# A change to a kernel

A Trainium2 kernel in raw Bass. Each change is traced through the code before it is run; then its result is given, and at the end why.

## The inputs

The reference program's inputs, by name, type and shape:

~~~text
x: float32 [16, 128, 512]
ctx_2048: float32 [16, 128, 512]
L0_attn_gamma: float32 [512]
L0_attn_Wq: float32 [512, 2048]
L0_attn_Wkv: float32 [512, 256]
L0_attn_Wo: float32 [2048, 512]
L0_xattn_w_in: float32 [384, 128]
L0_xattn_b_in: float32 [384]
L0_xattn_w_out: float32 [128, 128]
L0_xattn_b_out: float32 [128]
L0_xattn_w_ct: float32 [128, 128]
L0_xattn_b_ct: float32 [128]
L0_ffn_gate_w: float32 [2816, 512]
L0_ffn_down_w: float32 [512, 1408]
L0_ffn_gate_norm_w: float32 [512]
L0_ffn_down_norm_w: float32 [1408]
~~~

## The kernel

This version passes the check below. Parts that the changes do not touch are left out, as marked.

~~~python
import numpy as np
from contextlib import ExitStack
import concourse.bass as bass
from concourse import mybir
F32 = mybir.dt.float32
F32R = mybir.dt.float32r
BF16 = mybir.dt.bfloat16
ALU = mybir.AluOpType
ACT = mybir.ActivationFunctionType
AX = mybir.AxisListType
P = 128
B = 16
D = 512
KD = D // P
EPS = 1e-5
BIG = 1e30
H = 16
DH = 128
NG = 2
G = B // NG
HG = 4
U = H // HG
F = 1408
KF = F // P
def done(i, per, n, start=0):
    return i * per + n + 1 + start
def free(i, per, n):
    return i * per + n + 1
NQ = H * DH
PIECES = [(0, i * F, (i + 1) * F) for i in range(2 * KD)] + [(1, a * D, min(a + 3, KF) * D) for a in range(0, KF, 3)]
# ... lines 31 to 34 left out
def load_piece(sp, dram, n, to):
    i, lo, hi = PIECES[n]
    if i == 0:
        k, at = divmod(lo, 2 * F)
        return sp.dma_start(to[:, 0:hi - lo], dram["gateT"][k * P:(k + 1) * P, at:at + hi - lo])
    src = dram["downT"][lo // D * P:hi // D * P, :].rearrange("(k p) n -> p k n", p=P)
    return sp.dma_start(to[:, 0:hi - lo].rearrange("p (k n) -> p k n", n=D), src)
def norm_scales(nc, t, again, ctx):
    pool_done = ctx.enter_context(nc.semaphore("pool_done"))
    dve_done = ctx.enter_context(nc.semaphore("dve_done"))
    mv_done = ctx.enter_context(nc.semaphore("mv_done"))
    mean, var = t["mv"][:, :, 0], t["mv"][:, :, 1]
    half = t["half"][:, 0:1].to_broadcast([P, B])
    def gpsimd_part(pool):
        pool.wait_ge(dve_done, 1)
        pool.tensor_tensor(t["r1"][:, :], t["ve"][:, :], half, ALU.pow).then_inc(pool_done, 1)
        if again:
            pool.wait_ge(dve_done, 4)
            pool.tensor_tensor(t["r2"][:, :], t["ve"][:, :], half, ALU.pow).then_inc(pool_done, 1)
    def vector_part(dve, meanwhile=(lambda: None, lambda: None)):
# ... lines 55 to 57 left out
        dve.tensor_scalar(t["ve"][:, :], var, EPS, None, ALU.add).then_inc(dve_done, 1)
        meanwhile[0]()
        dve.wait_ge(pool_done, 1)
        if again:
            dve.tensor_tensor(t["r2"][:, :], t["r1"][:, :], t["r1"][:, :], ALU.mult).then_inc(dve_done, 1)
            dve.wait_ge(dve_done, 2)
            dve.tensor_tensor(t["r3"][:, :], t["r2"][:, :], var, ALU.mult).then_inc(dve_done, 1)
            dve.wait_ge(dve_done, 3)
            dve.tensor_scalar(t["ve"][:, :], t["r3"][:, :], EPS, None, ALU.add).then_inc(dve_done, 1)
            meanwhile[1]()
            dve.wait_ge(pool_done, 2)
            dve.tensor_tensor(t["scale"][:, :], t["r1"][:, :], t["r2"][:, :], ALU.mult).then_inc(dve_done, 1)
            dve.wait_ge(dve_done, 5)
        else:
            dve.tensor_copy(t["scale"][:, :], t["r1"][:, :]).then_inc(dve_done, 1)
            dve.wait_ge(dve_done, 2)
# ... lines 74 to 156 stand in the diff
    PAIRS = H // 2
# ... lines 158 to 163 stand in the diff
            return ctx.enter_context(nc.sbuf_tensor(f"a_{name}", shape, dt))
        def sem(name):
            return ctx.enter_context(nc.semaphore(f"a_{name}"))
        def bank(name):
            return ctx.enter_context(nc.psum_tensor(name, [P, 512], F32))
# ... lines 169 to 171 left out
        Yb = [bank(f"Yb{i}") for i in range(2)]
        xh = sb("xh", [P, NG, D], F32)
        xTh = sb("xTh", [P, KD, TK], F32R)
        xTl = sb("xTl", [P, KD, TK], F32R)
# ... lines 176 to 182 left out
        turned = sb("turned", [P, 512], F32)
        rmax = sb("rmax", [P, 16], F32)
# ... lines 185 to 196 stand in the diff
        xT_hi, v_hi = sem("xT_hi"), sem("v_hi")
        rot_parts, rot_ready, qh_ready, ql_ready = sem("rot_parts"), sem("rot_ready"), sem("qh_ready"), sem("ql_ready")
        s_full, s_shifted = sem("s_full"), sem("s_shifted")
        rmax_ready, mparts_ready, negm_ready = sem("rmax_ready"), sem("mparts_ready"), sem("negm_ready")
# ... lines 201 to 207 stand in the diff
            return not isinstance(g, int) or 0 <= g < G
        def before(g, s, k):
            return (g, s - k) if s >= k else (g - 1, s - k + STEPS)
# ... lines 211 to 221 left out
        def pairs_at(g, par, s):
            own = [(g, par, s + 3)] if s + 3 < PAIRS else []
# ... lines 224 to 232 stand in the diff
        def rbuf(par, r):
            return rot[(par * ROTS + r) % 2]
# ... lines 235 to 242 left out
        @block.tensor
        def _(pe):
            pe.sem_inc(s_shifted, SH0)
# ... lines 246 to 251 stand in the diff
                    for k in range(KD):
                        mm = pe.transpose(qbank(par, j)[:, k * P:(k + 1) * P], xh[:, j, k * P:(k + 1) * P], t["ident"][:, :])
                    mm.then_inc(q_full, 1)
            def project(out, w_hi, w_lo):
                for k in range(KD):
                    pe.matmul(out, w_hi(k), xTh[:, k, :], start=(k == 0), stop=False)
                    pe.matmul(out, w_hi(k), xTl[:, k, :], start=False, stop=False)
# ... lines 259 to 285 stand in the diff
                cols = slice(j * P, (j + 1) * P)
                pe.matmul(out, t["ident_b"][:, :], t["causal"][:, None, :].to_broadcast([P, HG, P]),
                          start=True, stop=False)
                pe.matmul(out, kh[par][:, cols], qh[u % 2][:, :, cols], start=False, stop=False)
# ... lines 290 to 295 stand in the diff
            def values(g, par, s):
                cols = slice(s % NG * P, (s % NG + 1) * P)
                pe.wait_ge(pl_ready, done(g, STEPS, s))
                pe.wait_ge(oN_ready, free(g, STEPS, s))
                pe.wait_ge(rl_ready, free(g, STEPS, s))
                pe.matmul(Lb[:, :], t["onesR"][:, :], ph[:, :], start=True, stop=False)
                pe.matmul(Lb[:, :], t["onesR"][:, :], pl[:, :], start=False, stop=True)
                pe.matmul(Ob[:, :], vh[par][:, cols], ph[:, :], start=True, stop=False)
                pe.matmul(Ob[:, :], vh[par][:, cols], pl[:, :], start=False, stop=False)
# ... lines 305 to 315 stand in the diff
                if real(pg):
                    shift(pg, ps)
# ... lines 318 to 323 left out
                late = s == STEPS - 3
                if real(pg) and not late:
# ... lines 326 to 333 stand in the diff
                if s == STEPS - 3 and real(g + 1):
                    keys_values(g + 1, 1 - par)
            groups(pe, step)
        @block.scalar
        def _(act):
# ... lines 339 to 344 stand in the diff
                act.activation(pr[:, :], Sb[s % 2][:, :], ACT.Exp, scale=DH ** -0.5).then_inc(pr_ready, 1)
                act.wait_ge(pr_ready, done(g, STEPS, s, PR0))
                act.activation(ph[:, :], pr[:, :], ACT.Copy).then_inc(ph_ready, 1)
            def reciprocals(g, s):
# ... lines 349 to 351 left out
                act.wait_ge(oN_ready, free(g, STEPS, s))
                act.activation(rl[:, :], Lb[:, :], ACT.Exp, scale=-1.0).then_inc(rl_ready, 1)
            def rotated_high(g, par, r):
                act.wait_ge(rot_ready, done(g, ROTS, r))
# ... lines 356 to 361 stand in the diff
                    for j in range(NG):
                        act.wait_ge(q_full, done(g + 1, USES, j))
                        act.activation(xTh[:, :, j * P:(j + 1) * P],
                                       qbank(1 - par, j)[:, :].rearrange("p (k c) -> p k c", k=KD), ACT.Copy).then_inc(xT_hi, 1)
                if s == STEPS - 2 and real(g + 1):
                    act.wait_ge(rot_parts, done(g + 1, 2 * ROTS + 1, 2))
                    act.activation(vh[1 - par][:, :], qbank(1 - par, KV)[:, TK:2 * TK], ACT.Copy).then_inc(v_hi, 1)
# ... lines 369 to 376 stand in the diff
                    act.activation(w_stage[:, 0:hi - lo], w_stage[:, 0:hi - lo], ACT.Abs,
                                   accum_out=t["w_part"][:, n:n + 1]).then_inc(w_summed, 1)
# ... lines 379 to 401 stand in the diff
                    pool.tensor_tensor(
                        Dg[0:32, :].rearrange("p (c i) -> p c i", i=32),
                        t["ident"][0:32, None, 0:32].to_broadcast([32, 16, 32]),
# ... lines 405 to 412 stand in the diff
            dve.sem_inc(q_free, QF0)
# ... lines 414 to 419 stand in the diff
                bank = qbank(par, n)
# ... lines 421 to 425 left out
                def product(dst, lo, hi, to, table, signal=rot_parts):
                    dve.tensor_tensor(dst[to:to + hi - lo, 0:width].rearrange("p (j c) -> p j c", c=P),
                                      bank[lo:hi, 0:width].rearrange("p (j c) -> p j c", c=P),
                                      t[table][lo:hi, None, :].to_broadcast([hi - lo, tokens, P]),
                                      ALU.mult).then_inc(signal, 1)
# ... lines 431 to 449 left out
            def normalise(g, s):
                dve.wait_ge(rl_ready, done(g, STEPS, s, RL0))
                dve.wait_ge(y_full, free(g, STEPS, s))
                dve.tensor_tensor(oN[:, s % 2, :], Ob[:, :], rl[:, :], ALU.mult).then_inc(oN_ready, 1)
            def add_to_x(g, s):
                dve.wait_ge(y_full, done(g, STEPS, s, Y0))
                if s >= NG:
                    dve.wait_ge(x_new, done(g, STEPS, s - NG, X0))
                xb = t["X"][:, bass.ds(g * NG + s % NG, 1), :].rearrange("p a d -> p (a d)")
                dve.tensor_tensor(xb, xb, Yb[s % 2][:, :], ALU.add).then_inc(x_new, 1)
            def statistics(group):
                dve.wait_ge(x_new, done(group, STEPS, STEPS - 1, X0))
# ... lines 462 to 468 stand in the diff
                if s == STEPS - 2 and real(g + 1):
                    dve.wait_ge(v_hi, done(g + 1, 1, 0))
                    dve.tensor_tensor(vl[1 - par][:, :], qbank(1 - par, KV)[:, TK:2 * TK], vh[1 - par][:, :].bitcast(F32),
                                      ALU.subtract).then_inc(q_free, 1)
# ... lines 473 to 499 stand in the diff
BAND = 64
TS = 64
NT = D // TS
PAIRS = XH // 2
WIN = 3 * TS
# ... lines 505 to 517 left out
def setup_cross(nc, t, dram):
    with ExitStack() as ctx:
        w_in = ctx.enter_context(nc.semaphore("w_in"))
        folded = ctx.enter_context(nc.semaphore("folded"))
        norm_gpsimd, norm_vector = norm_scales(nc, t, False, ctx)
# ... lines 523 to 525 left out
        block = ctx.enter_context(nc.Block())
# ... lines 527 to 530 left out
        def _(act):
            act.dma_start(band[:, :], dram["band"]).then_inc(band_in, 16)
            act.wait_ge(band_in, 16)
            act.activation(t["band"][:, :], band[:, :], ACT.Copy)
        @block.sync
        def _(sp):
            for name in names:
                sp.dma_start(t[name][:, :], dram[name]).then_inc(w_in, 16)
            sp.wait_ge(w_in, 16 * len(names))
        @block.tensor
        def _(pe):
            pe.wait_ge(w_in, 16 * len(names))
            pe.matmul(bv_out[:, 0:1], t["wout"][:, :], t["bv"][:, :], start=True, stop=True)
            pe.wait_ge(w_sized, 2)
            pe.matmul(bv_out[:, 2:4], t["ones"][:, :], w_size[:, :], start=True, stop=True).then_inc(folded, 1)
        @block.gpsimd
        def _(pool):
            norm_gpsimd(pool)
        @block.vector
        def _(dve):
            for i, first, last in ((0, 0, GATES), (1, GATES, len(PIECES))):
                dve.tensor_reduce(w_size[:, i:i + 1], t["w_part"][:, first:last], AX.X, ALU.add).then_inc(w_sized, 1)
            norm_vector(dve, (lambda: dve.memset(t["Vw"][1][:, :, :], 1.0),))
            dve.memset(t["Vw"][0][:, :, :], 1.0)
            dve.memset(t["mx"][:, :, :], 0.0)
            dve.wait_ge(w_in, 16 * len(names))
            dve.wait_ge(folded, 1)
            dve.tensor_tensor(t["bo"][:, :], bv_out[:, 0:1], t["bout"][:, :], ALU.add)
            for i in range(2):
                dve.tensor_scalar(w_mean[:, i:i + 1], bv_out[:, 2 + i:3 + i], 1.0 / (P * WIDTHS[i]), EPS, ALU.mult, ALU.max).then_inc(w_meant, 1)
            dve.wait_ge(w_meant, 2)
            dve.reciprocal(t["w_inv"][:, :], w_mean[:, :])
            dve.tensor_scalar(t["wf"][:, :], w_mean[:, :], 1.0 / 127.0, None, ALU.mult)
def real(b):
    return not isinstance(b, int) or 0 <= b < B
def cross(nc, t, dram):
    with ExitStack() as ctx:
        def sb(name, shape, dt):
            return ctx.enter_context(nc.sbuf_tensor(f"x_{name}", shape, dt))
        def sem(name):
            return ctx.enter_context(nc.semaphore(f"x_{name}"))
# ... lines 572 to 584 left out
        oN = sb("oN", [P, D], F32)
# ... lines 586 to 588 left out
        parts = {"q": nc.dram_tensor("q_parts", (3, P, D), BF16, kind="Internal").ap(),
                 "k": nc.dram_tensor("k_parts", (3, P, D), BF16, kind="Internal").ap()}
# ... lines 591 to 601 left out
        oU_scaled, oN_ready = sem("oU_scaled"), sem("oN_ready")
# ... lines 603 to 605 left out
        block = ctx.enter_context(nc.Block())
# ... lines 607 to 653 left out
            def project(b, half):
                wait(pe, x1_ready, b + 1)
                wait(pe, (q_rest, k_rest)[half], b)
                return pe.matmul(XY[:, half, :], t["wqk"][:, half * P:(half + 1) * P], x1[b % 2][:, :], start=True, stop=True)
# ... lines 658 to 776 left out
                pool.tensor_tensor(m3[half][:, 1, :], mr[half][:, :], t["ones"][0:32, 0:TS], ALU.mult).then_inc(m_mid, 1)
# ... lines 778 to 811 left out
            def keep(name, src, b, done_sem, read, runs, kept):
                wait(sp, read, runs * b)
                wait(sp, done_sem, b + 1)
                sp.dma_start(parts[name].rearrange("j p t -> p j t"), src[:, :, :]).then_inc(kept, 16)
# ... lines 816 to 849 left out
                dve.tensor_scalar(x1[b % 2][:, :], t["X"][:, b, :], t["scale"][:, b:b + 1], t["shift"][:, b:b + 1],
                                  ALU.mult, ALU.add).then_inc(x1_ready, 1)
# ... lines 852 to 903 left out
                            dve.scalar_tensor_tensor(out=t["X"][:, b - 3, :], in0=Ab[:, :], scalar=t["bct"][:, 0:1], in1=t["X"][:, b - 3, :],
                                                     op0=ALU.add, op1=ALU.add).then_inc(x_new, 1)
# ... lines 906 to 945 left out
        norm_gpsimd, norm_vector = norm_scales(nc, t, True, ctx)
        block = ctx.enter_context(nc.Block())
        @block.sync
        def _(sp):
            sp.dma_start(t["g1"][:, :], dram["g1"].rearrange("(a n) -> a n", a=1).to_broadcast([P, D])).then_inc(rows_in, 16)
            sp.dma_start(t["g2"][:, :], dram["g2"].rearrange("(a n) -> a n", a=1).to_broadcast([P, F])).then_inc(rows_in, 16)
            sp.wait_ge(rows_in, 32)
        @block.gpsimd
        def _(pool):
            norm_gpsimd(pool)
        @block.vector
        def _(dve):
            norm_vector(dve)
def ffn(nc, t, out):
    H0 = 2
    with ExitStack() as ctx:
        def sb(name, shape, dt):
            return ctx.enter_context(nc.sbuf_tensor(f"f_{name}", shape, dt))
        def sem(name):
            return ctx.enter_context(nc.semaphore(f"f_{name}"))
# ... lines 966 to 969 left out
        Yb = ctx.enter_context(nc.psum_tensor("Yf", [P, 512], F32))
# ... lines 971 to 998 left out
        y_full, x_done, out_done = sem("y_full"), sem("x_done"), sem("out_done")
        block = ctx.enter_context(nc.Block())
# ... lines 1001 to 1101 left out
                    pool.tensor_tensor(rms[:, :], hms[:, :], t["half"][:, :], ALU.pow).then_inc(rms_ready, 1)
# ... lines 1103 to 1113 left out
        def _(sp):
            with sp.Fori(0, B) as b:
                sp.wait_ge(x_done, b + 1)
                sp.dma_start(out[bass.ds(b, 1), :, :].rearrange("a t d -> t (a d)"),
                             t["X"][:, bass.ds(b, 1), :].rearrange("p a d -> p (a d)")).then_inc(out_done, 16)
            sp.wait_ge(out_done, 16 * B)
        @block.vector
        def _(dve):
# ... lines 1122 to 1127 left out
                dve.tensor_scalar(xn[:, :], row("X", b), t["scale"][:, bass.ds(b, 1)], t["shift"][:, bass.ds(b, 1)],
                                  ALU.mult, ALU.add).then_inc(xn_ready, 1)
# ... lines 1130 to 1152 left out
            def hidden(b, par, c):
                lo, hi = CHUNKS[c]
# ... lines 1155 to 1164 left out
            def hidden_maximum(b, c):
                lo, hi = CHUNKS[c]
# ... lines 1167 to 1222 left out
def program(nc, dram, out):
    with ExitStack() as ctx:
        def sb(name, shape, dt):
            return ctx.enter_context(nc.sbuf_tensor(name, shape, dt))
        t = {
            "X": sb("X", [P, B, D], F32),
            "ident": sb("ident", [P, P], F32), "ident_b": sb("ident_b", [P, P], BF16),
            "ones": sb("ones", [P, P], F32),
# ... lines 1231 to 1237 stand in the diff
        with ExitStack() as own:
            def sa(name, shape, dt):
                t[name] = own.enter_context(nc.sbuf_tensor(name, shape, dt))
            sa("cos", [P, P], F32)
            sa("onesR", [P, P], F32R)
            sa("Dg", [P, 512], F32R)
            sa("sinS", [P, P], F32)
# ... lines 1245 to 1255 stand in the diff
        t["gateQ"] = weights.enter_context(nc.sbuf_tensor("gateQ", [P, KD * 2 * F], BF16))
        t["downQ"] = weights.enter_context(nc.sbuf_tensor("downQ", [P, KF * D], BF16))
        t["wf"] = weights.enter_context(nc.sbuf_tensor("wf", [P, 2], F32))
        with ExitStack() as own:
            def sa(name, shape, dt):
                t[name] = own.enter_context(nc.sbuf_tensor(name, shape, dt))
# ... lines 1262 to 1273 left out
            t["Vw"] = [own.enter_context(nc.sbuf_tensor(f"Vw{i}", [P, NT, P], F32)) for i in range(2)]
# ... lines 1275 to 1278 left out
        with ExitStack() as own:
            def sa(name, shape, dt):
                t[name] = own.enter_context(nc.sbuf_tensor(name, shape, dt))
# ... lines 1282 to 1285 left out
def constants():
    inv = (1.0 / 10000.0 ** (np.arange(0, DH, 2, dtype=np.float32) / np.float32(DH))).astype(np.float32)
    angle = np.arange(P, dtype=np.float32)[None, :] * inv[:, None]
    cos, sin = np.cos(angle), np.sin(angle)
# ... lines 1290 to 1300 left out
def cross_layout(w_in, b_in, w_out, b_out, w_ct, b_ct):
    cols = (np.arange(XD)[:, None] + np.arange(XH)[None, :] * XD).reshape(-1)
    cols = np.concatenate([cols, P + cols])
    w_in, w_out = np.asarray(w_in), np.asarray(w_out)
    b_in, b_out, b_ct = np.asarray(b_in), np.asarray(b_out), np.asarray(b_ct)
    heads = np.array([[slot_of(p, hh) for p in range(PAIRS)] for hh in range(2)])
# ... lines 1307 to 1309 left out
    half = np.arange(P) // XD % 2
# ... lines 1311 to 1318 left out
def kernel(**inputs):
# ... lines 1320 to 1326 left out
    dram = {name[3:]: nc.dram_tensor(name, a.shape, mybir.dt.from_np(a.dtype), kind="ExternalInput").ap()
# ... lines 1328 to 1332 left out
~~~

## The check

Each version is built for the chip and then run in the instruction-level simulator with its race detector on. The run must end, and the outputs must be finite and agree with the reference within bounds. A version can fail by a data race, a semaphore race, a deadlock, NaN or inf, wrong values, a read of memory that it has not written, or a refusal by the build. The simulator fills memory that was never written with NaN and refuses most reads of bytes that still belong to an earlier tile.

## Change 1, to the kernel above

~~~diff
--- before.py
+++ after.py
@@ -74,83 +74,10 @@
         dve.scalar_tensor_tensor(out=t["shift"][:, :], in0=mean, scalar=-1.0, in1=t["scale"][:, :],
                                  op0=ALU.mult, op1=ALU.mult)
     return gpsimd_part, vector_part
-def setup_attention(nc, t, dram):
-    with ExitStack() as ctx:
-        def sem(name):
-            return ctx.enter_context(nc.semaphore(name))
-        QUARTER = B // 4
-        x_in = [sem(f"x_in{i}") for i in range(4)]
-        consts_in = sem("consts_in")
-        gamma_in = sem("gamma_in")
-        wq_in = [sem(f"wq_in{k}") for k in range(KD)]
-        wkv_in = sem("wkv_in")
-        hi_done = sem("hi_done")
-        const_set = sem("const_set")
-        stage = ctx.enter_context(nc.sbuf_tensor("stage", [P, KD * NQ], F32))
-        causal = ctx.enter_context(nc.sbuf_tensor("causal_f32", [P, P], F32))
-        wkv = ctx.enter_context(nc.sbuf_tensor("wkv", [P, KD, 2 * DH], F32))
-        stats_done = sem("stats_done")
-        norm_gpsimd, norm_vector = norm_scales(nc, t, True, ctx)
-        block = ctx.enter_context(nc.Block())
-        names = ("ident", "cos", "sinS")
-        @block.sync
-        def _(sp):
-            for i in range(4):
-                b = i * QUARTER
-                sp.dma_start(t["X"][:, b:b + QUARTER, :], dram["x"][b:b + QUARTER].rearrange("b t d -> t b d")).then_inc(x_in[i], 16)
-            for k in range(1, KD, 2):
-                sp.dma_start(stage[:, k * NQ:(k + 1) * NQ], dram["Wq"][k * P:(k + 1) * P, :]).then_inc(wq_in[k], 16)
-        @block.gpsimd
-        def _(pool):
-            with nc.allow_non_contiguous_dma(reason="512 numbers, once"):
-                pool.dma_start(t["gamma"][:, :], dram["gamma"].rearrange("(k p) -> p k", p=P)).then_inc(gamma_in, 16)
-            pool.dma_start(wkv[:, :, :], dram["Wkv"].rearrange("(k p) n -> p k n", p=P)).then_inc(wkv_in, 16)
-            for k in range(0, KD, 2):
-                pool.dma_start(stage[:, k * NQ:(k + 1) * NQ], dram["Wq"][k * P:(k + 1) * P, :]).then_inc(wq_in[k], 16)
-            for name in names:
-                pool.dma_start(t[name][:, :], dram[name]).then_inc(consts_in, 16)
-            pool.dma_start(causal[:, :], dram["causal"]).then_inc(consts_in, 16)
-            pool.memset(t["half"][:, :], -0.5).then_inc(const_set, 1)
-            pool.memset(t["Dg"][:, :].bitcast(F32), 0.0).then_inc(const_set, 1)
-            pool.wait_ge(const_set, 2)
-            norm_gpsimd(pool)
-        @block.scalar
-        def _(act):
-            act.wait_ge(gamma_in, 16)
-            act.wait_ge(wkv_in, 16)
-            for k in range(KD):
-                act.activation(t["WkvH"][:, k, :], wkv[:, k, :], ACT.Copy, scale=t["gamma"][:, k:k + 1]).then_inc(hi_done, 1)
-            for k in range(KD):
-                act.wait_ge(wq_in[k], 16)
-                act.activation(t["WqH"][:, k, :], stage[:, k * NQ:(k + 1) * NQ], ACT.Copy,
-                               scale=t["gamma"][:, k:k + 1]).then_inc(hi_done, 1)
-            act.wait_ge(consts_in, (len(names) + 1) * 16)
-            act.activation(t["ident_b"][:, :], t["ident"][:, :], ACT.Copy)
-            act.activation(t["causal"][:, :], causal[:, :], ACT.Copy)
-            act.dma_start(t["Wo"][:, :, :], dram["Wo"].rearrange("(h p) n -> p h n", p=P)).then_inc(t["wo_in"], 16)
-        @block.vector
-        def _(dve):
-            dve.memset(t["ones"][:, :], 1.0).then_inc(t["ones_set"], 1)
-            dve.wait_ge(t["ones_set"], 1)
-            dve.tensor_copy(t["onesR"][:, :], t["ones"][:, :])
-            dve.wait_ge(gamma_in, 16)
-            dve.wait_ge(wkv_in, 16)
-            for k in range(KD):
-                dve.wait_ge(hi_done, k + 1)
-                dve.scalar_tensor_tensor(out=t["WkvL"][:, k, :], in0=wkv[:, k, :], scalar=t["gamma"][:, k:k + 1],
-                                         in1=t["WkvH"][:, k, :].bitcast(F32), op0=ALU.mult, op1=ALU.subtract)
-            for b in range(B):
-                dve.wait_ge(x_in[b // QUARTER], 16)
-                dve.bn_stats(t["stats"][:, b, :], t["X"][:, b, :]).then_inc(stats_done, 1)
-            dve.wait_ge(stats_done, B)
-            def low_parts(first):
-                for k in (first, first + 1):
-                    dve.wait_ge(wq_in[k], 16)
-                    dve.wait_ge(hi_done, KD + k + 1)
-                    dve.scalar_tensor_tensor(out=t["WqL"][:, k, :], in0=stage[:, k * NQ:(k + 1) * NQ],
-                                             scalar=t["gamma"][:, k:k + 1], in1=t["WqH"][:, k, :].bitcast(F32),
-                                             op0=ALU.mult, op1=ALU.subtract)
-            norm_vector(dve, (lambda: low_parts(0), lambda: low_parts(2)))
+def plain_and_rounded(nc, ctx, name, shape):
+    with nc.sbuf_tensor(f"{name}_plain", shape, F32) as plain:
+        pass
+    return plain, ctx.enter_context(nc.sbuf_tensor(name, shape, F32R))
 def attention(nc, t, dram):
     STEPS = U * NG
     TK = NG * P
@@ -158,6 +85,8 @@
     KV = NG
     USES = NG + 1 + PAIRS
     ROTS = 1 + PAIRS
+    X_RUNS = ((0, NG), (NG, B // 2), (B // 2, B))
+    SUMMED_FIRST = len(PIECES) - STEPS
     QF0, QL0, SH0, PR0, OL0, RL0, ON0, Y0, X0, DG0 = 2, 2, 1, 2, 1, 1, 1, 2, 2, 1
     with ExitStack() as ctx:
         def sb(name, shape, dt):
@@ -185,12 +114,31 @@
         mparts = sb("mparts", [32, 4, 16], F32)
         negm = sb("negm", [32, 16], F32)
         Dg = t["Dg"]
-        pr = sb("pr", [P, 512], F32)
+        def two(name, shape):
+            return plain_and_rounded(nc, ctx, f"a_{name}", shape)
+        pr, pl = two("pr", [P, 512])
         ph = sb("ph", [P, 512], F32R)
-        pl = sb("pl", [P, 512], F32R)
         rl = sb("rl", [P, 512], F32)
-        oN = sb("oN", [P, 2, 512], F32)
+        oN, oL = two("oN", [P, 2, 512])
+        oH = sb("oH", [P, 2, 512], F32R)
+        causal = sb("causal", [P, P], F32)
         w_stage = sb("w_stage", [P, WIDEST], F32)
+        WqH, WqL, WkvH, WkvL = t["WqH"], t["WqL"], t["WkvH"], t["WkvL"]
+        Wq, Wkv = t["Wq"], t["Wkv"]
+        WoH = [sb(f"WoH{i}", [P, HG, D], F32R) for i in range(2)]
+        WoLp, WoL = zip(*(two(f"WoL{i}", [P, HG, D]) for i in range(2)))
+        wo_parts = nc.dram_tensor("wo_parts", (U, 2, P, HG * D), F32, kind="Internal").ap()
+        x_in = [sem(f"x_in{i}") for i in range(len(X_RUNS))]
+        gamma_in, consts_in, masks_in = sem("gamma_in"), sem("consts_in"), sem("masks_in")
+        wkv_in, wq_in = sem("wkv_in"), [sem(f"wq_in{c}") for c in range(U)]
+        const_set, onesR_set, masks_ready = sem("const_set"), sem("onesR_set"), sem("masks_ready")
+        kv_high, kv_low = sem("kv_high"), sem("kv_low")
+        wq0_high, wq0_low = sem("wq0_high"), sem("wq0_low")
+        wq_scaled, wq_high, wq_low = sem("wq_scaled"), sem("wq_high"), sem("wq_low")
+        stats_done, mv_done, norm_step, pow_done = sem("stats_done"), sem("mv_done"), sem("norm_step"), sem("pow_done")
+        shift_done = sem("shift_done")
+        wo_raw, wo_in = [sem(f"wo_raw{i}") for i in range(2)], [sem(f"wo_in{i}") for i in range(2)]
+        wo_high, wo_low, wo_kept = sem("wo_high"), sem("wo_low"), [sem(f"wo_kept{u}") for u in range(U)]
         w_in, w_summed = sem("w_in"), sem("w_summed")
         xh_ready = sem("xh_ready")
         q_full, q_free = sem("q_full"), sem("q_free")
@@ -201,7 +149,7 @@
         dg_ready = sem("dg_ready")
         pr_ready, ph_ready, pl_ready, ol_full = sem("pr_ready"), sem("ph_ready"), sem("pl_ready"), sem("ol_full")
         lnl_ready, rl_ready = sem("lnl_ready"), sem("rl_ready")
-        oN_ready = sem("oN_ready")
+        oN_ready, oH_ready, oL_ready = sem("oN_ready"), sem("oH_ready"), sem("oL_ready")
         y_full, x_new = sem("y_full"), sem("x_new")
         block = ctx.enter_context(nc.Block())
         def real(g):
@@ -224,9 +172,10 @@
             following = {STEPS - 2: [0, 1], STEPS - 1: [2]}.get(s, [])
             return [p for p in own + [(g + 1, 1 - par, m) for m in following] if real(p[0])]
         def summed_at(g, s):
-            first = len(PIECES) // 2
-            if isinstance(g, int) and g in (0, G - 1) and s < first:
-                return [s + (first if g else 0)]
+            if isinstance(g, int) and g == 0 and 3 <= s < 3 + SUMMED_FIRST:
+                return [s - 3]
+            if isinstance(g, int) and g == G - 1:
+                return [SUMMED_FIRST + s]
             return []
         def qbank(par, n):
             return Qb[(par * USES + n) % 2]
@@ -246,6 +195,8 @@
             pe.sem_inc(ol_full, OL0)
             pe.sem_inc(y_full, Y0)
             def transposes(g, par):
+                if isinstance(g, int) and g == 0:
+                    pe.wait_ge(consts_in, 16 * 3)
                 for j in range(NG):
                     pe.wait_ge(xh_ready, done(g, NG, j))
                     pe.wait_ge(q_free, free(g, USES, j))
@@ -259,27 +210,36 @@
                     mm = pe.matmul(out, w_lo(k), xTh[:, k, :], start=False, stop=(k == KD - 1))
                 return mm
             def keys_values(g, par):
+                if isinstance(g, int) and g == 0:
+                    pe.wait_ge(kv_low, KD)
                 pe.wait_ge(q_free, done(g, USES, NG - 1, QF0))
                 bank = qbank(par, KV)
-                project(bank[:, 0:TK], lambda k: t["WkvH"][:, k, 0:DH], lambda k: t["WkvL"][:, k, 0:DH])
+                project(bank[:, 0:TK], lambda k: WkvH[:, k, 0:DH], lambda k: WkvL[:, k, 0:DH])
                 for j in range(NG):
                     out = bank[:, TK + j * P:TK + (j + 1) * P]
                     cols = slice(j * P, (j + 1) * P)
                     for k in range(KD):
-                        pe.matmul(out, xTh[:, k, cols], t["WkvH"][:, k, DH:], start=(k == 0), stop=False)
-                        pe.matmul(out, xTh[:, k, cols], t["WkvL"][:, k, DH:], start=False, stop=False)
-                        mm = pe.matmul(out, xTl[:, k, cols], t["WkvH"][:, k, DH:], start=False, stop=(k == KD - 1))
+                        pe.matmul(out, xTh[:, k, cols], WkvH[:, k, DH:], start=(k == 0), stop=False)
+                        pe.matmul(out, xTh[:, k, cols], WkvL[:, k, DH:], start=False, stop=False)
+                        mm = pe.matmul(out, xTl[:, k, cols], WkvH[:, k, DH:], start=False, stop=(k == KD - 1))
                 mm.then_inc(q_full, 1)
             def project_pair(g, par, m):
                 n = NG + 1 + m
+                if isinstance(g, int) and g == 0:
+                    if m < 2:
+                        pe.wait_ge(wq0_low, KD)
+                    else:
+                        pe.wait_ge(wq_low, m - 1)
                 pe.wait_ge(q_free, free(g, USES, n))
                 for i in range(2):
                     cols = slice((2 * m + i) * DH, (2 * m + i + 1) * DH)
-                    mm = project(qbank(par, n)[:, i * TK:(i + 1) * TK], lambda k: t["WqH"][:, k, cols],
-                                 lambda k: t["WqL"][:, k, cols])
+                    mm = project(qbank(par, n)[:, i * TK:(i + 1) * TK], lambda k: WqH[:, k, cols],
+                                 lambda k: WqL[:, k, cols])
                 mm.then_inc(q_full, 1)
             def scores(g, par, s):
                 u, j = divmod(s, NG)
+                if isinstance(g, int) and (g, s) == (0, 0):
+                    pe.wait_ge(masks_ready, 2)
                 pe.wait_ge(ql_ready, done(g, ROTS, 2 * u + 2, QL0))
                 pe.wait_ge(pr_ready, free(g, STEPS, s))
                 out = Sb[s % 2][:, :]
@@ -290,6 +250,8 @@
                 pe.matmul(out, kh[par][:, cols], ql[u % 2][:, :, cols], start=False, stop=False)
                 pe.matmul(out, kl[par][:, cols], qh[u % 2][:, :, cols], start=False, stop=True).then_inc(s_full, 1)
             def shift(g, s):
+                if isinstance(g, int) and (g, s) == (0, 0):
+                    pe.wait_ge(onesR_set, 1)
                 pe.wait_ge(dg_ready, done(g, STEPS, s, DG0))
                 pe.matmul(Sb[s % 2][:, :], t["onesR"][:, :], Dg[:, :],
                           start=False, stop=True, skip_group_check=True).then_inc(s_shifted, 1)
@@ -305,11 +267,17 @@
                 pe.matmul(Ob[:, :], vl[par][:, cols], ph[:, :], start=False, stop=True).then_inc(ol_full, 1)
             def out_projection(g, s):
                 u = s // NG
-                pe.wait_ge(oN_ready, done(g, STEPS, s, ON0))
+                pe.wait_ge(oL_ready, done(g, STEPS, s))
+                if isinstance(g, int) and g == 0:
+                    pe.wait_ge(wo_low, HG * (u + 1))
+                else:
+                    pe.wait_ge(wo_in[u % 2], (g - 1) * (32 * U // 2) + 32 * (u // 2 + 1))
                 pe.wait_ge(x_new, free(g, STEPS, s))
                 for i in range(HG):
-                    mm = pe.matmul(Yb[s % 2][:, :], oN[:, s % 2, i * P:(i + 1) * P], t["Wo"][:, HG * u + i, :],
-                                   start=(i == 0), stop=(i == HG - 1))
+                    high, low = oH[:, s % 2, i * P:(i + 1) * P], oL[:, s % 2, i * P:(i + 1) * P]
+                    pe.matmul(Yb[s % 2][:, :], high, WoH[u % 2][:, i, :], start=(i == 0), stop=False)
+                    pe.matmul(Yb[s % 2][:, :], high, WoL[u % 2][:, i, :], start=False, stop=False)
+                    mm = pe.matmul(Yb[s % 2][:, :], low, WoH[u % 2][:, i, :], start=False, stop=(i == HG - 1))
                 mm.then_inc(y_full, 1)
             def step(g, par, s):
                 pg, ps = before(g, s, 1)
@@ -326,8 +294,6 @@
                     values(pg, par if s >= 1 else 1 - par, ps)
                 og, os = before(g, s, 2)
                 if real(og):
-                    if isinstance(og, int) and (og, os) == (0, 0):
-                        pe.wait_ge(t["wo_in"], 16)
                     out_projection(og, os)
                 if real(pg) and late:
                     values(pg, par, ps)
@@ -339,6 +305,38 @@
             act.preload_act_table_set("natural_log_exp_and_others")
             act.sem_inc(pr_ready, PR0)
             act.sem_inc(rl_ready, RL0)
+            with nc.allow_non_contiguous_dma(reason="512 numbers, once"):
+                act.dma_start(t["gamma"][:, :], dram["gamma"].rearrange("(k p) -> p k", p=P)).then_inc(gamma_in, 16)
+            def key_weights_high():
+                act.wait_ge(gamma_in, 16)
+                act.wait_ge(wkv_in, 16)
+                for k in range(KD):
+                    act.activation(WkvH[:, k, :], Wkv[:, k, :], ACT.Copy,
+                                   scale=t["gamma"][:, k:k + 1]).then_inc(kv_high, 1)
+            def first_query_weights_high():
+                act.wait_ge(wq_in[0], 16)
+                for k in range(KD):
+                    act.activation(WqH[:, k, 0:D], Wq[:, k, 0:D], ACT.Copy,
+                                   scale=t["gamma"][:, k:k + 1]).then_inc(wq0_high, 1)
+            def query_weights_high(m):
+                act.wait_ge(wq_in[m // 2], 16)
+                cols = slice(m * TK, (m + 1) * TK)
+                for k in range(KD):
+                    act.activation(Wq[:, k, cols], Wq[:, k, cols], ACT.Copy,
+                                   scale=t["gamma"][:, k:k + 1]).then_inc(wq_scaled, 1)
+                act.wait_ge(wq_scaled, KD * (m - 1))
+                act.activation(WqH[:, :, cols], Wq[:, :, cols], ACT.Copy).then_inc(wq_high, 1)
+            def masks():
+                act.wait_ge(consts_in, 16 * 3)
+                act.wait_ge(masks_in, 16)
+                act.activation(t["ident_b"][:, :], t["ident"][:, :], ACT.Copy).then_inc(masks_ready, 1)
+                act.activation(t["causal"][:, :], causal[:, :], ACT.Copy).then_inc(masks_ready, 1)
+            def out_weights_high(u):
+                act.wait_ge(wo_raw[u % 2], 16 * (u // 2 + 1))
+                act.activation(WoH[u % 2][:, :, :], WoLp[u % 2][:, :, :], ACT.Copy).then_inc(wo_high, 1)
+            def outputs_high(g, s):
+                act.wait_ge(oN_ready, done(g, STEPS, s, ON0))
+                act.activation(oH[:, s % 2, :], oN[:, s % 2, :], ACT.Copy).then_inc(oH_ready, 1)
             def exponentials(g, s):
                 act.wait_ge(s_shifted, done(g, STEPS, s, SH0))
                 act.wait_ge(ol_full, free(g, STEPS, s))
@@ -356,6 +354,9 @@
                 act.activation(rot_dst(True, False, par, r), rbuf(par, r)[:, 0:rot_width(r)], ACT.Copy).then_inc(qh_ready, 1)
             def step(g, par, s):
                 pg, ps = before(g, s, 1)
+                first = isinstance(g, int) and g == 0
+                if isinstance(g, int) and (g, s) == (-1, 0):
+                    key_weights_high()
                 if real(pg):
                     exponentials(pg, ps)
                 if s == STEPS - 3 and real(g + 1):
@@ -369,8 +370,24 @@
                     rotated_high(g + 1, 1 - par, 0)
                 if real(pg):
                     reciprocals(pg, ps)
+                if isinstance(g, int) and (g, s) == (-1, STEPS - 3):
+                    first_query_weights_high()
+                    query_weights_high(2)
+                    masks()
+                    query_weights_high(3)
+                if isinstance(g, int) and (g, s) == (-1, STEPS - 2):
+                    query_weights_high(4)
                 for pair_g, pair_par, m in pairs_at(g, par, s):
                     rotated_high(pair_g, pair_par, 1 + m)
+                if isinstance(g, int) and (g, s) == (-1, STEPS - 1):
+                    query_weights_high(5)
+                    query_weights_high(6)
+                if first and s == 0:
+                    query_weights_high(7)
+                if first and s in (1, 2, 5, 6):
+                    out_weights_high((0, 1, 2, 3)[(1, 2, 5, 6).index(s)])
+                if real(pg):
+                    outputs_high(pg, ps)
                 for n in summed_at(g, s):
                     i, lo, hi = PIECES[n]
                     act.wait_ge(w_in, 16 * (n + 1))
@@ -379,23 +396,120 @@
             groups(act, step)
         @block.sync
         def _(sp):
-            for n in range(len(PIECES)):
+            def rows(i):
+                lo, hi = X_RUNS[i]
+                sp.dma_start(t["X"][:, lo:hi, :], dram["x"][lo:hi].rearrange("b t d -> t b d")).then_inc(x_in[i], 16)
+            def query_weights(c):
+                sp.dma_start(Wq[:, :, c * D:(c + 1) * D],
+                             dram["Wq"][:, c * D:(c + 1) * D].rearrange("(k p) n -> p k n", p=P)).then_inc(wq_in[c], 16)
+            def out_weights(u):
+                sp.dma_start(WoLp[u % 2][:, :, :],
+                             dram["Wo"][u * HG * P:(u + 1) * HG * P, :].rearrange("(h p) n -> p h n", p=P)).then_inc(wo_raw[u % 2], 16)
+            def keep(u):
+                sp.wait_ge(wo_low, HG * (u + 1))
+                for part, src in ((0, WoH), (1, WoL)):
+                    sp.dma_start(wo_parts[u, part], src[u % 2][:, :, :].rearrange("p h n -> p (h n)").bitcast(F32)).then_inc(wo_kept[u], 16)
+            def slot_free(g, u):
+                sp.wait_ge(y_full, done(g, STEPS, NG * u + NG - 1, Y0))
+            def summed(n):
                 if n > 0:
                     sp.wait_ge(w_summed, n)
                 load_piece(sp, dram, n, w_stage).then_inc(w_in, 16)
+            rows(0)
+            sp.dma_start(Wkv[:, :, :], dram["Wkv"].rearrange("(k p) n -> p k n", p=P)).then_inc(wkv_in, 16)
+            for name in ("ident", "cos", "sinS"):
+                sp.dma_start(t[name][:, :], dram[name]).then_inc(consts_in, 16)
+            query_weights(0)
+            sp.dma_start(causal[:, :], dram["causal"]).then_inc(masks_in, 16)
+            query_weights(1)
+            rows(1)
+            query_weights(2)
+            query_weights(3)
+            rows(2)
+            out_weights(0)
+            out_weights(1)
+            keep(0)
+            summed(0)
+            keep(1)
+            slot_free(0, 0)
+            sp.wait_ge(wo_kept[0], 32)
+            out_weights(2)
+            summed(1)
+            summed(2)
+            slot_free(0, 1)
+            sp.wait_ge(wo_kept[1], 32)
+            out_weights(3)
+            summed(3)
+            keep(2)
+            summed(4)
+            keep(3)
+            for n in range(5, len(PIECES)):
+                summed(n)
         @block.gpsimd
         def _(pool):
+            pool.memset(t["half"][:, :], -0.5).then_inc(const_set, 1)
+            pool.memset(Dg[:, :].bitcast(F32), 0.0).then_inc(const_set, 1)
+            pool.wait_ge(const_set, 2)
             pool.sem_inc(dg_ready, DG0)
             pool.sem_inc(ql_ready, QL0)
+            def power(i, n):
+                lo, hi = X_RUNS[i]
+                pool.wait_ge(norm_step, 5 * i + (1, 4)[n])
+                pool.tensor_tensor(t[("r1", "r2")[n]][:, lo:hi], t["ve"][:, lo:hi], t["half"][:, 0:1].to_broadcast([P, hi - lo]),
+                                   ALU.pow).then_inc(pow_done, 1)
+            def query_weights_low(m):
+                pool.wait_ge(wq_high, m - 1)
+                cols = slice(m * TK, (m + 1) * TK)
+                pool.tensor_tensor(WqL[:, :, cols], Wq[:, :, cols], WqH[:, :, cols].bitcast(F32),
+                                   ALU.subtract).then_inc(wq_low, 1)
+            def out_weights_low(u, heads):
+                for i in heads:
+                    pool.wait_ge(wo_high, u + 1)
+                    pool.tensor_tensor(WoL[u % 2][:, i, :], WoLp[u % 2][:, i, :], WoH[u % 2][:, i, :].bitcast(F32),
+                                       ALU.subtract).then_inc(wo_low, 1)
+            def out_weights_again(g, u):
+                pool.wait_ge(y_full, done(g, STEPS, NG * u + NG - 1, Y0))
+                for part, dst in ((0, WoH), (1, WoL)):
+                    pool.dma_start(dst[u % 2][:, :, :].rearrange("p h n -> p (h n)"),
+                                   wo_parts[(u + 2) % U, part].bitcast(F32R)).then_inc(wo_in[u % 2], 16)
+            def outputs_low(g, s):
+                pool.wait_ge(oH_ready, done(g, STEPS, s))
+                pool.tensor_tensor(oL[:, s % 2, :], oN[:, s % 2, :], oH[:, s % 2, :].bitcast(F32), ALU.subtract).then_inc(oL_ready, 1)
             def rotated_low(g, par, r):
                 pool.wait_ge(qh_ready, done(g, ROTS, r))
                 pool.tensor_tensor(rot_dst(False, True, par, r), rbuf(par, r)[:, 0:rot_width(r)],
                                    rot_dst(True, False, par, r).bitcast(F32), ALU.subtract).then_inc(ql_ready, 1)
             def step(g, par, s):
+                og, os = before(g, s, 2)
+                if real(og):
+                    outputs_low(og, os)
+                wg, ws = before(g, s, 4)
+                if real(wg) and ws % NG == 0:
+                    u = ws // NG
+                    if isinstance(wg, int) and wg == 0:
+                        if u in (2, 3):
+                            pool.wait_ge(wo_kept[u - 2], 32)
+                            pool.wait_ge(wo_kept[u], 32)
+                            out_weights_again(wg, u)
+                    elif not isinstance(wg, int) or wg < G - 1 or u < 2:
+                        out_weights_again(wg, u)
+                first = isinstance(g, int) and g == 0
+                if isinstance(g, int) and (g, s) == (-1, 0):
+                    power(0, 0)
+                    power(0, 1)
+                if isinstance(g, int) and (g, s) == (-1, STEPS - 3):
+                    power(1, 0)
+                    query_weights_low(2)
+                if first and s in (4, STEPS - 2):
+                    out_weights_low(1 if s == 4 else 2, (2, 3))
+                if first and s == 2:
+                    out_weights_low(0, (2, 3))
                 pg, ps = before(g, s, 1)
                 if real(pg):
                     pool.wait_ge(ph_ready, done(pg, STEPS, ps))
                     pool.tensor_tensor(pl[:, :], pr[:, :], ph[:, :].bitcast(F32), ALU.subtract).then_inc(pl_ready, 1)
+                if first and s == STEPS - 1:
+                    out_weights_low(3, (0, 1))
                 if real(g):
                     pool.wait_ge(negm_ready, done(g, STEPS, s))
                     pool.wait_ge(s_shifted, free(g, STEPS, s))
@@ -405,8 +519,28 @@
                         negm[:, :, None].to_broadcast([32, 16, 32]), ALU.mult).then_inc(dg_ready, 1)
                 if s == STEPS - 2 and real(g + 1):
                     rotated_low(g + 1, 1 - par, 0)
+                if isinstance(g, int) and (g, s) == (-1, STEPS - 2):
+                    query_weights_low(3)
                 for pair_g, pair_par, m in pairs_at(g, par, s):
                     rotated_low(pair_g, pair_par, 1 + m)
+                if isinstance(g, int) and (g, s) == (-1, STEPS - 1):
+                    power(1, 1)
+                    query_weights_low(4)
+                if first and s == 0:
+                    query_weights_low(5)
+                    query_weights_low(6)
+                if first and s == 1:
+                    query_weights_low(7)
+                    out_weights_low(0, (0, 1))
+                if first and s == 3:
+                    out_weights_low(1, (0, 1))
+                    power(2, 0)
+                if first and s == 4:
+                    power(2, 1)
+                if first and s == STEPS - 3:
+                    out_weights_low(2, (0, 1))
+                if first and s == STEPS - 1:
+                    out_weights_low(3, (2, 3))
             groups(pool, step)
         @block.vector
         def _(dve):
@@ -414,6 +548,50 @@
             dve.sem_inc(oN_ready, ON0)
             dve.sem_inc(x_new, X0)
             half = P // 2
+            dve.memset(t["ones"][:, :], 1.0).then_inc(t["ones_set"], 1)
+            dve.wait_ge(t["ones_set"], 1)
+            dve.tensor_copy(t["onesR"][:, :], t["ones"][:, :]).then_inc(onesR_set, 1)
+            def row_statistics(i, lo, hi):
+                dve.wait_ge(x_in[i], 16)
+                for b in range(lo, hi):
+                    dve.bn_stats(t["stats"][:, b, :], t["X"][:, b, :]).then_inc(stats_done, 1)
+            def norm(i, n):
+                lo, hi = X_RUNS[i]
+                mean, var = t["mv"][:, lo:hi, 0], t["mv"][:, lo:hi, 1]
+                ve, r1, r2, r3 = (t[name][:, lo:hi] for name in ("ve", "r1", "r2", "r3"))
+                at = 5 * i
+                if n == 0:
+                    dve.wait_ge(stats_done, hi)
+                    for b in range(lo, hi):
+                        dve.bn_aggr(t["mv"][:, b, :], t["stats"][:, b, :]).then_inc(mv_done, 1)
+                    dve.wait_ge(mv_done, hi)
+                    dve.tensor_scalar(ve, var, EPS, None, ALU.add).then_inc(norm_step, 1)
+                elif n == 1:
+                    dve.wait_ge(pow_done, 2 * i + 1)
+                    dve.tensor_tensor(r2, r1, r1, ALU.mult).then_inc(norm_step, 1)
+                    dve.wait_ge(norm_step, at + 2)
+                    dve.tensor_tensor(r3, r2, var, ALU.mult).then_inc(norm_step, 1)
+                    dve.wait_ge(norm_step, at + 3)
+                    dve.tensor_scalar(ve, r3, EPS, None, ALU.add).then_inc(norm_step, 1)
+                else:
+                    dve.wait_ge(pow_done, 2 * i + 2)
+                    dve.tensor_tensor(t["scale"][:, lo:hi], r1, r2, ALU.mult).then_inc(norm_step, 1)
+                    dve.wait_ge(norm_step, at + 5)
+                    dve.scalar_tensor_tensor(out=t["shift"][:, lo:hi], in0=mean, scalar=-1.0, in1=t["scale"][:, lo:hi],
+                                             op0=ALU.mult, op1=ALU.mult).then_inc(shift_done, 1)
+            def key_weights_low():
+                dve.wait_ge(gamma_in, 16)
+                dve.wait_ge(wkv_in, 16)
+                for k in range(KD):
+                    dve.wait_ge(kv_high, k + 1)
+                    dve.scalar_tensor_tensor(out=WkvL[:, k, :], in0=Wkv[:, k, :], scalar=t["gamma"][:, k:k + 1],
+                                             in1=WkvH[:, k, :].bitcast(F32), op0=ALU.mult, op1=ALU.subtract).then_inc(kv_low, 1)
+            def first_query_weights_low():
+                dve.wait_ge(wq_in[0], 16)
+                for k in range(KD):
+                    dve.wait_ge(wq0_high, k + 1)
+                    dve.scalar_tensor_tensor(out=WqL[:, k, 0:D], in0=Wq[:, k, 0:D], scalar=t["gamma"][:, k:k + 1],
+                                             in1=WqH[:, k, 0:D].bitcast(F32), op0=ALU.mult, op1=ALU.subtract).then_inc(wq0_low, 1)
             def rotate(g, par, r):
                 n = KV + r
                 width = rot_width(r)
@@ -462,7 +640,14 @@
                 for b in range(group * NG, (group + 1) * NG):
                     dve.bn_stats(t["stats"][:, b, :], t["X"][:, b, :])
             def step(g, par, s):
+                if isinstance(g, int) and (g, s) == (-1, 0):
+                    row_statistics(0, *X_RUNS[0])
+                    norm(0, 0)
+                    norm(0, 1)
+                    norm(0, 2)
                 if s == STEPS - 2 and real(g + 1):
+                    if isinstance(g, int) and g == -1:
+                        dve.wait_ge(consts_in, 16 * 3)
                     rotate(g + 1, 1 - par, 0)
                 if real(g):
                     maxima(g, s)
@@ -473,27 +658,53 @@
                 pg, ps = before(g, s, 3)
                 if real(pg):
                     add_to_x(pg, ps)
+                if isinstance(g, int) and (g, s) == (0, 4):
+                    norm(2, 1)
                 if s == STEPS - 3 and real(g + 1):
                     for j in range(NG):
                         dve.wait_ge(xT_hi, done(g + 1, NG, j))
                         cols = slice(j * P, (j + 1) * P)
                         dve.tensor_tensor(xTl[:, :, cols], qbank(1 - par, j)[:, :].rearrange("p (k c) -> p k c", k=KD),
                                           xTh[:, :, cols].bitcast(F32), ALU.subtract).then_inc(q_free, 1)
+                if isinstance(g, int) and (g, s) == (-1, STEPS - 3):
+                    first_query_weights_low()
+                    row_statistics(1, *X_RUNS[1])
+                    norm(1, 0)
                 for pair_g, pair_par, m in pairs_at(g, par, s):
                     rotate(pair_g, pair_par, 1 + m)
                 pg, ps = before(g, s, 1)
                 if real(pg):
                     normalise(pg, ps)
+                if isinstance(g, int) and (g, s) == (-1, STEPS - 1):
+                    norm(1, 1)
+                if isinstance(g, int) and g == 0:
+                    if s < 3:
+                        lo = X_RUNS[2][0]
+                        row_statistics(2, lo + 3 * s, min(lo + 3 * s + 3, B))
+                    if s == 0:
+                        norm(1, 2)
+                    if s == 2:
+                        norm(2, 0)
+                    if s == STEPS - 3:
+                        norm(2, 2)
+                    if s == STEPS - 1:
+                        dve.wait_ge(shift_done, 3)
                 if isinstance(g, int) and g == G - 1 and s < G - 1:
                     statistics(s)
                 if isinstance(g, int) and g == G and s == 3:
                     statistics(G - 1)
                 if s == STEPS - 4 and real(g + 1):
+                    if isinstance(g, int) and g == -1:
+                        dve.wait_ge(shift_done, 1)
+                    if isinstance(g, int) and g == 0:
+                        dve.wait_ge(shift_done, 2)
                     for j in range(NG):
                         b = (g + 1) * NG + j
                         row = t["X"][:, bass.ds(b, 1), :].rearrange("p a d -> p (a d)")
                         dve.tensor_scalar(xh[:, j, :], row, t["scale"][:, bass.ds(b, 1)], t["shift"][:, bass.ds(b, 1)],
                                           ALU.mult, ALU.add).then_inc(xh_ready, 1)
+                    if isinstance(g, int) and g == -1:
+                        key_weights_low()
             groups(dve, step)
 XH = 8
 XD = P // XH
@@ -1231,7 +1442,6 @@
             "half": sb("half", [P, 1], F32), "w_part": sb("w_part", [P, len(PIECES)], F32),
             "stats": sb("stats", [P, B, 6], F32), "mv": sb("mv", [P, B, 2], F32),
         }
-        t["wo_in"] = ctx.enter_context(nc.semaphore("wo_in"))
         t["ones_set"] = ctx.enter_context(nc.semaphore("ones_set"))
         for name in ("ve", "r1", "r2", "r3", "scale", "shift"):
             t[name] = sb(name, [P, B], F32)
@@ -1245,11 +1455,9 @@
             sa("causal", [P, P], BF16)
             sa("gamma", [P, KD], F32)
             sa("WqH", [P, KD, NQ], F32R)
-            sa("WqL", [P, KD, NQ], F32R)
+            t["Wq"], t["WqL"] = plain_and_rounded(nc, own, "WqL", [P, KD, NQ])
             sa("WkvH", [P, KD, 2 * DH], F32R)
-            sa("WkvL", [P, KD, 2 * DH], F32R)
-            sa("Wo", [P, H, D], F32)
-            setup_attention(nc, t, dram)
+            t["Wkv"], t["WkvL"] = plain_and_rounded(nc, own, "WkvL", [P, KD, 2 * DH])
             attention(nc, t, dram)
         weights = ctx.enter_context(ExitStack())
         t["w_inv"] = weights.enter_context(nc.sbuf_tensor("w_inv", [P, 2], F32))
~~~

### Trace

1. The hunks in order.
 - `setup_attention` goes (its block, `wo_in`, `const_set`); `plain_and_rounded` gives an F32 and an F32R tensor of one size in turn.
 - New constants: `X_RUNS`, `SUMMED_FIRST`.
 - Buffers: `pr`/`pl` and `oN`/`oL` share bytes; `oH`, `causal`, `WoH`, `WoLp`/`WoL` (2 slots), DRAM `wo_parts`, about 35 semaphores.
 - `summed_at` is re-timed.
 - PE: waits for constants, weights, masks, onesR; output projection in three F32R products.
 - ACT: high parts of weights and outputs, gamma DMA.
 - SP: all input loads but gamma's, `keep`, pieces.
 - Pool: constants, powers, low parts, `out_weights_again`.
 - DVE: ones, statistics and norm in three runs, low parts.
 - `program`: `Wo` and the setup call go; `Wq`/`WqL` and `Wkv`/`WkvL` share bytes.

2. Constants: STEPS=8, USES=11, ROTS=9, U=4, G=8, 12 pieces. `SUMMED_FIRST` is 4: group 0 sums n=0..3 at s=3..6, group 7 sums n=4..11 at s=0..7. Every piece comes once and in order, so `w_in` at `16 * (n + 1)` matches.

3. Is `pr` overwritten while PE still reads `pl`? `exponentials` waits `ol_full` at `free(g, STEPS, s)` = 8g+s+1; with OL0=1 that means `values` of step s-1 completed. Pool subtracts in place after `ph_ready`, elementwise, same start. PE waits `pl_ready`. Closed by the `ol_full` wait.

4. `oN`/`oL`/`oH`, slot s%2. `normalise` waits `y_full` at 8g+s+1 with Y0=2, so projections through s-2 are complete. ACT waits `oN_ready` with ON0, Pool waits `oH_ready`, PE waits `oL_ready`. For s=2: `y_full` ≥ 3 means projection 0 finished. The chain also protects `oH[0]`, written only after that `oN_ready`.

5. Work the setup block's end used to guarantee. `ident`: PE waits `consts_in` 48; Pool's diagonal waits `negm_ready` from DVE, which waited 48 before `rotate` at (-1,6). `cos`/`sinS`: the same DVE wait. `ident_b` and BF16 `causal`: `masks_ready` 2 before scores(0,0). `onesR`: `onesR_set` before shift(0,0), ahead of the first `values`. `Dg` and `half`: Pool waits `const_set` 2 before it raises `dg_ready`. Gamma: both readers wait `gamma_in`. Nothing is read unwritten.

6. Norm semaphores. Run 0: `stats_done` 2, `mv_done` 2, `norm_step` 1; power at 1; then 2, 3, 4; power at 4; scale is 5. Run 1: `stats_done` 8, `norm_step` 6 to 10, `pow_done` 3 and 4. Run 2: bn_stats on rows 8-10, 11-13, 14-15 reaches 16; `norm_step` 11 to 15, `pow_done` 5 and 6. Pool's `5 * i + (1, 4)[n]` gives 1,4,6,9,11,14. The second power overwrites `r2` only after step 4, past its reader. Reads of scale/shift wait `shift_done` 1 (rows 0-1), 2 (rows 2-3), and 3 at the end of group 0.

7. Can Pool and DVE block each other there? Pool (-1,5) needs norm(1,0), at DVE (-1,5). Pool (-1,7) needs `norm_step` 9 from DVE (-1,7), after its rotations. DVE (0,0) needs `pow_done` 4 from Pool (-1,7). Pool (0,3) needs 11 from DVE (0,2); DVE (0,4) needs `pow_done` 5; Pool (0,4) ends on 14; DVE (0,5) needs 6. Every edge goes forward.

8. Query weights. Columns 0:512 are pairs 0 and 1, closed by `wq0_high` and `wq0_low` 4. For m=2 ACT scales four slices (`wq_scaled` 4 = KD*(m-1)), rounds, and `wq_high` is 1; Pool waits m-1=1; PE waits `wq_low` 1. For m=7: 24, 6, 6. Pool has m=3 at (-1,6), before pair 3 is projected at (0,0), and m=7 at (0,1), before (0,4). Aliased `WqL` is written after its source is read. `WkvL` has `kv_high` per k.

9. `Wo` slots in group 0. Raw u=0 and u=1 load; ACT rounds u=0..3 at s=1,2,5,6; Pool completes `wo_low` 4, 8, 12, 16 at s=2,4,6,7. Projections of u=0,1,2 start at PE s=2,4,6, and u=3 at (1,0). Slot 0 reload: `y_full` ≥ 4 means steps 0 and 1 projected at PE s=2,3; `wo_kept[0]` 32 means both copies read it. ACT s=5 waits `wo_raw[0]` 32. Slot 1 waits `y_full` ≥ 6, reached at PE s=5, before ACT s=6.

10. Does SP's sequential order lock? ACT s=3 needs piece 0, after keep(0), which needs `wo_low` 4 from Pool s=2. ACT s=4 needs piece 1, after keep(1): `wo_low` 8 at the start of Pool s=4, which needs ACT s=3's `oH_ready`. `outputs_high` precedes the sum inside each ACT step. Piece 3 follows `out_weights(3)`, which needs PE s=5; ACT needs it at s=6. No cycle.

11. Later groups. Pool at s=0 with wg, u=2 reloads part 0 after `y_full` 8(wg)+8, that is, step 5's projection; for wg=0 it also waits `wo_kept[0]` and `wo_kept[2]`. `wo_in[0]` runs 32 (g=1,u=0), 64 (u=2), 96 (g=2,u=0); PE asks (g-1)*64+32*(u//2+1): the same numbers. Last group: u<2 loads parts 2 and 3, PE asks 448. A second pair on one semaphore starts only after the first was consumed.

12. This depends on `wg` being integer 0 at g=1, s=0..3, and `og` at g=1, s=0 and 1. Were group 1 inside a register loop, `isinstance(wg, int)` would fail, the `wo_kept` waits would vanish and PE's threshold would be 0. The body of `groups` is left out; the branch `if u in (2, 3)` under `wg == 0` is reachable only with group 1 unrolled. Open, with no printed line against it.

13. Legality. `out_weights_again` has an F32R source and destination; the Trainium skill's DMA page says a float32r destination always casts and casts belong to GpSimd, and Pool issues it. `keep` bitcasts to F32 on SP, no cast. Pool's subtractions are all SBUF. PE pairs F32R with F32R.

14. Space. Minus `Wo` 32768 and one 2048 buffer; plus 32768, `oH` 4096, `causal` 512: net growth 2560 bytes. A sum with the unprinted lines taken as kh, kl, vh, vl, qh, ql and two rot buffers: 34996 + 77584 + 97152 = 209732, against about 208 KiB in the skill's SBUF page. It fits on that reading; those shapes are not printed.

15. Sharing in `plain_and_rounded` needs the freed range handed out again; equal sizes and immediate reallocation support it, though no printed line states the allocator's choice.

16. No printed line gives a fault. The riskiest new access is the Pool reload of `WoH`/`WoL`; the `y_full` and `wo_kept` waits close it. What remains is the unseen `groups` and the tight space. The forecast is a pass.

Verdict before the run: it passes the check (chance of passing: 73 in 100).

### Result

The version failed with a data race.

~~~text
RaceCondition: Single-core race (core 0)
WRITE(a_WoH0) without proper synchronization with prior op READ(a_WoH0) that updates a_wo_kept2 to 16, but this WRITE only waited on a_wo_kept2 >= 0. Both are SDMA packets (numbered per (queue, engine) ring, over the whole run, in the order their producers registered them): prior is packets on HWDGE queue of SP (qSPDynamicHW) engines 0,1,2,3,4,5,6,7,8,9,10,11,12,13,14,15 (#24 on engine 0); current is packets on SWDGE queue 0 (qPoolDynamic) engines 0,1,2,3,4,5,6,7,8,9,10,11,12,13,14,15 (#0 on engine 0): different DMA queues, and nothing but a waited semaphore orders packets across queues. Remed [cut]
Prior Instruction I-2950 :  SP DMACopy wait:S[a_wo_low]>=12 out=[dt.float32@wo_parts_set+1048576:[[2048, 128], [1, 2048]]] in=[dt.float32@a_WoH0_set:[[2048, 128], [1, 2048]]] queue=qSPDynamicHW mode=Copy oob_is_err=True cce_op=AluOpType.bypass single_packet=False ant_dge_precooked=True  update:S[a_wo_kept2]+=16
Current Instruction I-3126 :  PL DMACopy wait:S[a_y_full]>=R[Pool_tmp_3123] out=[dt.float32r@a_WoH0_set:[[2048, 128], [1, 2048]]] in=[dt.float32r@wo_parts_set:[[2048, 128], [1, 2048]]] queue=qPoolDynamic mode=Copy oob_is_err=True cce_op=AluOpType.bypass single_packet=False ant_dge_precooked=False  update:S[a_wo_in0]+=16
~~~

## Trying a fix

Step 12's open case holds: `a_y_full` compared with `R[Pool_tmp_3123]` shows a register `wg`, so the WoH0 reload skipped `wo_kept[2]`. The repair must issue both `wo_kept` waits there, and `wo_low` 16 on PE, whose register-group threshold is 0. The message is cut after "Remed".

~~~diff
--- before.py
+++ after.py
@@ -272,4 +272,5 @@
                     pe.wait_ge(wo_low, HG * (u + 1))
                 else:
+                    pe.wait_ge(wo_low, HG * U)
                     pe.wait_ge(wo_in[u % 2], (g - 1) * (32 * U // 2) + 32 * (u // 2 + 1))
                 pe.wait_ge(x_new, free(g, STEPS, s))
@@ -493,4 +494,7 @@
                             out_weights_again(wg, u)
                     elif not isinstance(wg, int) or wg < G - 1 or u < 2:
+                        if u in (2, 3):
+                            pool.wait_ge(wo_kept[u - 2], 32)
+                            pool.wait_ge(wo_kept[u], 32)
                         out_weights_again(wg, u)
                 first = isinstance(g, int) and g == 0
~~~

The reload of slots 0 and 1 now follows both copies out, whichever form `wg` has. The counts 32 and 16 are reached once and stay, so later groups pass. `keep(2)` and `keep(3)` need only group 0's ACT sums and Pool low parts, so no cycle appears. No space is added. A fault in a later group or phase, hidden by this early stop, remains the main risk. Chance of passing: 77 in 100.

The patched version passed the check.

The run confirms the `wo_kept` waits cure the race in the check; the patched version was not run on a chip. The run does not show that the `wo_low` hunk is needed. "must issue both `wo_kept` waits" asks for more than is needed: SP waits for `wo_kept[0]` and `wo_kept[1]` before it issues `keep(2)` and `keep(3)`, so the wait for `wo_kept[u]` already implies the one for `wo_kept[u - 2]`. "register-group threshold is 0" holds only for u=3 of group 0. "need only group 0's ACT sums and Pool low parts" is false: `slot_free(0, 1)` precedes `keep(2)` and waits for PE's projections. The change stays whole; the unsafe refill-save overlap goes.

## Why change 1 failed

The rule comes from the message and the Trainium skill's DMA page: nothing but a waited completion semaphore orders DMAs on different queues. Before the change `Wo` was loaded once and never refilled, so one `wo_in` wait was enough. On a chip the refill could land before the save has read the slot, leaving part 0's weights in `wo_parts[2]`; whether timing would expose it is not run.

The trace in hindsight. Step 12 found the exact mechanism, "the `wo_kept` waits would vanish", then left it "Open, with no printed line against it". Printed lines did speak against it: `elif not isinstance(wg, int)`, `bass.ds(g * NG + s % NG, 1)` and `real`'s first test point to a register `g`, and the integer cases named for `g` are -1, 0, G-1 and G. Group 1 has no case of its own. The body of `groups` is left out, so these lines only suggest a register trip for group 1; the message's register operand settles it. Since `before(g, s, 4)` gives u=2 and u=3 of group 0 only from g=1, the guarded branch needs an integer 1 there.

Step 11's "for wg=0 it also waits `wo_kept[0]` and `wo_kept[2]`" is therefore false, and so is step 16's use of it. Step 10 tested `keep` for deadlock only.

Step 12's second remark, PE's threshold of 0, is right: (0-1)·64 + 64 = 0 for u=3. The patched version adds a wait for `wo_low` 16 there. PE's `oL_ready` wait of 7 already comes from a Pool instruction issued after Pool's `wo_low` work, so the added wait is likely not needed by the checker.

To carry over. When a first-trip wait sits behind `isinstance(g, int)` and the index is shifted back by `before`, work out which trip reaches it and whether the index is still an integer there. A DMA refill of a slot on another queue than the save of that slot must be ordered, by a wait or a chain of waits, after the completion of that save; within one ring a later packet's write follows an earlier packet's read without one.
